# A change to a kernel

A Trainium2 kernel in raw Bass. Each change is traced through the code before it is run; then its result is given, and at the end why.

## The inputs

The reference program's inputs, by name, type and shape:

~~~text
L0_attn_x: float32 [8, 256, 128]
L0_attn_Wq: float32 [512, 128]
L0_attn_Wk: float32 [512, 128]
L0_attn_Wv: float32 [1024, 128]
L0_attn_Wg: float32 [1024, 128]
L0_attn_Wo: float32 [128, 1024]
L0_attn_gn_weight: float32 [1024]
L0_attn_gn_bias: float32 [1024]
L0_ffn_ln1_g: float32 [128]
L0_ffn_ln1_b: float32 [128]
L0_ffn_w_qkv: float32 [128, 384]
L0_ffn_b_qkv: float32 [384]
L0_ffn_w_o: float32 [128, 128]
L0_ffn_b_o: float32 [128]
L0_ffn_ln2_g: float32 [128]
L0_ffn_ln2_b: float32 [128]
L0_ffn_gate_w: float32 [128, 8]
L0_ffn_gate_b: float32 [8]
L0_ffn_W1: float32 [8, 128, 512]
L0_ffn_b1: float32 [8, 512]
L0_ffn_W2: float32 [8, 512, 128]
L0_ffn_b2: float32 [8, 128]
~~~

## The kernel

This version passes the check below. Parts that the changes do not touch are left out, as marked.

~~~python
from contextlib import ExitStack
import numpy as np
import concourse.bass as bass
from concourse import mybir
F32 = mybir.dt.float32
F32R = mybir.dt.float32r
U32 = mybir.dt.uint32
ALU = mybir.AluOpType
ACT = mybir.ActivationFunctionType
AX = mybir.AxisListType
P = 128
SEQ = 256
D = 128
CT = 4
CH = CT * P
CB = CH // SEQ
EPS = 1e-5
HA, DK = 16, 8
# ... lines 19 to 24 stand in the diff
        self.sem, self.per = sem, per
    def __call__(self, n, k):
        return n * self.per + k
def constants(NT):
    inv = (1.0 / np.float32(10000.0) ** (np.arange(0, DR, 2, dtype=np.float32) / np.float32(DR))).astype(np.float32)
    fr = np.arange(SEQ, dtype=np.float32)[:, None] * inv[None, :]
    emb = np.concatenate([fr, fr], -1)
    cos = np.tile(np.cos(emb).T, (2, 1)).astype(np.float32)
    sin = np.tile(np.sin(emb).T * np.where(np.arange(DR) < DR // 2, -1.0, 1.0)[:, None], (2, 1)).astype(np.float32)
    gamma = 1.0 - np.exp2(-5.0 - np.arange(HR, dtype=np.float64))
    s = np.arange(P)[:, None]
    dec = np.zeros((P, HR, 3 * P))
    for h in range(HR):
        rel = np.arange(P)[None, :] - s
        diag = np.where(rel >= 0, gamma[h] ** np.maximum(rel, 0), 0.0)
        dec[:, h, 0:P] = diag
# ... lines 41 to 53 stand in the diff
def laid_out(w):
    def strips(v):
        v = v.reshape(-1, GA, 4, 1, DK)
        return np.concatenate([v, v, v, np.zeros_like(v)], 3).reshape(-1, GA * P)
# ... lines 58 to 60 left out
    bqk = np.stack([strips(bias[k * D:(k + 1) * D]).reshape(GA, P).T for k in range(2)], 1)
# ... lines 62 to 76 left out
def build(nc, a, out):
    x_d = a["L0_attn_x"]
    NTOK = x_d.shape[0] * x_d.shape[1]
    NT = NTOK // P
    NCH = NTOK // CH
    ctx = ExitStack()
    scope = [ctx]
    with ctx:
        def sb(name, shape, dt=F32):
            return scope[0].enter_context(nc.sbuf_tensor(name, shape, dt))
        def sg(name, per):
            return Signal(ctx.enter_context(nc.semaphore(name)), per)
# ... lines 89 to 94 left out
        wkp = sb("wkp", [P, GA, 4, 4, DK])
        wo = sb("wo", [P, D])
        gate_w = sb("gate_w", [P, E])
        b2 = sb("b2", [E, D])
        bqk = sb("bqk", [P, 2, GA])
        bql = sb("bql", [P, 2, GA])
        bv_bc = sb("bv_bc", [P, D])
        bo_bc = sb("bo_bc", [P, D])
# ... lines 103 to 118 stand in the diff
        mv = sb("mv", [P, CT, 2])
        r1 = sb("r1", [P, CT])
        r12 = sb("r12", [P, CT])
        z = sb("z", [P, CT, D])
# ... lines 123 to 125 left out
        h2l = sb("h2l", [P, CH], F32R)
        hid = sb("hid", [P, 2, FT, CH])
        tmp = sb("tmp", [P, 2, CH])
        ew = sb("ew", [P, CT, E])
        xn = sb("xn", [P, CT, D])
        hT = sb("hT", [P, CH])
        tqk = sb("tqk", [P, 2, CH])
        hi = sb("hi", [P, 2, CH], F32R)
# ... lines 134 to 141 stand in the diff
        x1 = sb("x1", [P, CT, D])
        st2 = sb("st2", [P, CT, 6])
        mv2 = sb("mv2", [P, CT, 2])
        r2 = sb("r2", [P, CT])
# ... lines 146 to 152 left out
        ev = sb("ev", [P, CT])
        den = sb("den", [P, CT])
        gw1 = sb("gw1", [P, CT])
        gw2 = sb("gw2", [P, CT])
# ... lines 157 to 162 stand in the diff
        sc = sb("sc", [P, 2, 3 * P])
        ost = sb("ost", [P, 2, 2, 6])
        omv = sb("omv", [P, 2, 2, 2])
        ors = sb("ors", [P, 2, 3, 2])
        oh = sb("oh", [P, 2, 2, P])
        on = sb("on", [P, 2, SEQ])
        sg1 = sb("sg1", [P, HR, SEQ])
        zT = sb("zT", [P, SEQ])
        th = sb("th", [P, 2, 2 * SEQ])
        qkr = [sb("qr", [P, 2, 4, SEQ]), sb("kr", [P, 2, 4, SEQ])]
# ... lines 173 to 186 stand in the diff
            stat=8, rstd=1, z=4, chain_z=1).items()}
        r.update({k: sg("r_" + k, v) for k, v in dict(
            zTp=1, zT=1, qkp=4, qk=4, swap_q=64, swap_k=64, swap_sin=4, cos=4, rot=4, vp=4, vr=4, gp=4, th=4, sgT=4, scp=8, sc=8, op=8, ost=16, omv=16,
            chain=8, ors=8, shift=8, oh=16, ohTp=8, on=8, yT=8, wop=1, x_done=1).items()})
        swapped = r["swap_q"], r["swap_k"]
        stored = ctx.enter_context(nc.semaphore("stored"))
        passed = ctx.enter_context(nc.semaphore("passed"))
        x_flat = x_sb[:].rearrange("p n d -> p (n d)")
# ... lines 195 to 201 stand in the diff
            if rnd == 0:
                eng.pre(e, n0, 0)
            eng.turn(e, n0 - 1, -1, False, True, False)
            eng.steps(e, n0, 0, False, True)
            eng.turn(e, n0, 0, True, True, False)
            with e.Fori(1, NCH - 1) as c:
                eng.steps(e, c + n0, c, True, True)
                eng.turn(e, c + n0, c, True, True, True)
            last = n0 + NCH - 1
# ... lines 211 to 220 left out
        START, FILL = 2, 3
# ... lines 222 to 224 left out
            def fill(many):
                nonlocal piece
                for _ in range(many if on else 0):
                    do(piece)
                    piece += 1
# ... lines 230 to 269 left out
        class SpRet:
            @staticmethod
            def piece(e, s, c, bb, p, base=6):
                if p in (2, 4):
                    b = p // 2 - 1
                    e.wait_ge(r["qk"].sem, r["qk"](s, p))
                    for i in range(4):
                        lo, other = i * DR // 2, (i ^ 1) * DR // 2
                        e.dma_start(swap[lo:lo + DR // 2, b, :, :], qkr[b][other:other + DR // 2, bb, :, :]).then_inc(swapped[b].sem, 16)
# ... lines 279 to 284 left out
        def _(e):
            e.dma_start(x_sb[:, 0:CT, :], x_tok[:, 0:CT, :]).then_inc(ld["x0"], 16)
            for dst, src in (
                (ident[:], a["c_ident"]), (vec[:], a["vec"]), (wv[:], a["wv"]), (bqk[:], a["bqk"]), (bql[:], a["bql"]),
                (wqp[:].rearrange("p g j a k -> p (g j a k)"), a["wqp"]), (wkp[:].rearrange("p g j a k -> p (g j a k)"), a["wkp"]),
                (bv_bc[:], a["L0_ffn_b_qkv"][2 * D:3 * D].partition_broadcast(P)), (mask[:], a["c_mask"]),
            ):
# ... lines 292 to 298 stand in the diff
                e.dma_start(dst, src).then_inc(ld["late"], 16)
            e.dma_start(w1_in, a["w1"].rearrange("p x f -> p (x f)")).then_inc(ld["moe"], 16)
# ... lines 301 to 309 stand in the diff
                e.wait_ge(f["x_done"].sem, f["x_done"](c + NCH, 1))
                e.dma_start(out_tok[:, bass.ds(c * CT, CT), :], x_sb[:, bass.ds(c * CT, CT), :]).then_inc(stored, 16)
            e.wait_ge(stored, 16 * NCH)
        class PoolFfn:
            @staticmethod
            def pre(e, n, c):
                e.wait_ge(f["stat"].sem, f["stat"](n, 8))
                e.sem_inc(passed)
                e.tensor_scalar(ln_t[:, 0, :], mv[:, :, 1], 1.0, EPS, ALU.mult, ALU.add).then_inc(f["chain"].sem, 1)
                e.wait_ge(f["chain"].sem, f["chain"](n, 1))
                e.sem_inc(passed)
                e.tensor_tensor(r1[:], ln_t[:, 0, :], mhalf[:], ALU.pow).then_inc(f["chain"].sem, 1)
                e.wait_ge(f["chain"].sem, f["chain"](n, 2))
                e.sem_inc(passed)
                e.tensor_tensor(ln_t[:, 1, :], r1[:], r1[:], ALU.mult).then_inc(f["chain"].sem, 1)
                e.wait_ge(f["chain"].sem, f["chain"](n, 3))
                e.sem_inc(passed)
                e.tensor_tensor(ln_t[:, 2, :], ln_t[:, 1, :], mv[:, :, 1], ALU.mult).then_inc(f["chain"].sem, 1)
                e.wait_ge(f["chain"].sem, f["chain"](n, 4))
                e.sem_inc(passed)
                e.tensor_scalar(ln_t[:, 3, :], ln_t[:, 2, :], 1.0, EPS, ALU.mult, ALU.add).then_inc(f["chain"].sem, 1)
                e.wait_ge(f["chain"].sem, f["chain"](n, 5))
                e.sem_inc(passed)
                e.tensor_tensor(ln_t[:, 4, :], ln_t[:, 3, :], mhalf[:], ALU.pow).then_inc(f["chain"].sem, 1)
                e.wait_ge(f["chain"].sem, f["chain"](n, 6))
                e.sem_inc(passed)
                e.tensor_tensor(r12[:], r1[:], ln_t[:, 4, :], ALU.mult).then_inc(f["rstd"].sem, 1)
# ... lines 337 to 342 stand in the diff
                    e.sem_inc(passed)
                    e.tensor_scalar(ln_t[:, 5, :], mv2[:, :, 1], 1.0, EPS, ALU.mult, ALU.add).then_inc(f["chain2"].sem, 1)
                    e.wait_ge(f["chain2"].sem, f["chain2"](n, 1))
                    e.sem_inc(passed)
# ... lines 347 to 349 left out
            def piece(e, n, c, piece):
# ... lines 351 to 354 left out
                before = f["acc"] if x else f["acc0"]
                e.wait_ge(before.sem, before(n, x or 1))
                e.sem_inc(passed)
                xc = x_flat[:, bass.ds(c * CH, CH)]
                e.tensor_tensor(xc, xc, tmp[:, x % 2, :], ALU.add).then_inc((f["acc"] if x < E - 1 else f["x_done"]).sem, 1)
# ... lines 360 to 376 stand in the diff
                    PoolFfn.piece(e, n, c, piece)
        class PoolRet:
            @staticmethod
            def norm(e, c):
                e.wait_ge(r["stat"].sem, r["stat"](c, 8))
                e.sem_inc(passed)
                e.tensor_scalar(ln_t[:, 0, :], mv[:, :, 1], 1.0, EPS, ALU.mult, ALU.add).then_inc(r["chain_z"].sem, 1)
                e.wait_ge(r["chain_z"].sem, r["chain_z"](c, 1))
                e.sem_inc(passed)
                e.tensor_tensor(r1[:], ln_t[:, 0, :], mhalf[:], ALU.pow).then_inc(r["rstd"].sem, 1)
            @staticmethod
            def piece(e, s, c, bb, p, base=6):
                if p in SIN:
# ... lines 390 to 392 left out
                    e.tensor_tensor(part, part, cos[:].unsqueeze(1).broadcast_to([P, 2, SEQ]), ALU.mult).then_inc(r["cos"].sem, 1)
            @staticmethod
            def steps(e, c, steps, before, after):
                def group_rstd(u):
# ... lines 397 to 400 left out
                    e.tensor_scalar(ors[:, b, 0, :], omv[:, b, :, 1], 1.0, EPS, ALU.mult, ALU.add).then_inc(r["chain"].sem, 1)
                    e.wait_ge(r["chain"].sem, r["chain"](2 * c, u + 1))
                    e.sem_inc(passed)
                    e.tensor_tensor(ors[:, b, 1, :], ors[:, b, 0, :], mhalf[:, 0:2], ALU.pow).then_inc(r["ors"].sem, 1)
                def gate(u):
                    h, bb = u % HR, u // HR % 2
                    e.wait_ge(r["on"].sem, r["on"](2 * c, u + 1))
                    if h == 0:
                        e.wait_ge(r["sgT"].sem, r["sgT"](2 * c, 4 * (u // HR) + 4))
                    e.tensor_tensor(yT[:, bb, h, :], on[:, u % 2, :], sgT[bb][:, h, :], ALU.mult).then_inc(r["yT"].sem, 1)
                for u in steps:
                    if on_way(u - 4, before):
                        gate(u - 4)
                    planned(e, PoolRet, c, u, 0, before, after)
                    if on_way(u - 1, before):
                        group_rstd(u - 1)
                    planned(e, PoolRet, c, u, 1, before, after)
                    if u == 3 and after:
                        PoolRet.norm(e, c + 1)
                    if u == 3 and not after:
                        PoolFfn.pre(e, NCH, 0)
# ... lines 422 to 431 stand in the diff
                e.bn_stats(s_[:, t, :], src(t)).then_inc(sig.sem, 1)
            for t in range(CT):
                e.wait_ge(sig.sem, sig(n, t + 1))
                e.sem_inc(passed)
                e.bn_aggr(m_[:, t, :], s_[:, t, :]).then_inc(sig.sem, 1)
        class DveFfn:
# ... lines 438 to 441 left out
            def rows(e, n, c):
                e.wait_ge(f["stat"].sem, f["stat"](n, 8))
                e.wait_ge(f["rstd"].sem, f["rstd"](n, 1))
                for t in range(CT):
                    e.tensor_scalar(z[:, t, :], x_flat[:, bass.ds((c * CT + t) * D, D)], mv[:, t, 0:1], r12[:, t:t + 1],
                                    ALU.subtract, ALU.mult).then_inc(f["z"].sem, 1)
            @staticmethod
            def pre(e, n, c):
                DveFfn.stats(e, n, c)
                DveFfn.rows(e, n, c)
            @staticmethod
            def pack(e, n, i):
                e.wait_ge(f["hi"].sem, f["hi"](n, i + 1))
                e.wait_ge(f["tqk"].sem, f["tqk"](n, i + 1))
                e.scalar_tensor_tensor((kp if i % 2 else qp)[:, i // 2, :], hi[:, i % 2, :], mask[:, 1, i % 2:i % 2 + 1], tqk[:, i % 2, :],
                                       ALU.mult, ALU.add).then_inc(f["pack"].sem, 1)
# ... lines 458 to 470 stand in the diff
                                rec[:, s % 2, :, :].unsqueeze(3).broadcast_to([P, 2, 4, DK]), ALU.mult).then_inc(f["o_tm"].sem, 1)
            @staticmethod
            def biggest(e, n, s, pr, moe):
                e.wait_ge(f["s_ps"].sem, f["s_ps"](n, 2 * s + pr + 1))
                e.tensor_reduce(msp[:, s % 2, :, 64 * pr + AUG:64 * pr + AUG + 33:32].rearrange("p q j -> p j q"),
                                ps[:, score_banks(2 * s + pr, moe), :].rearrange("p j (q k) -> p j q k", q=2), AX.X, ALU.max, negate=True).then_inc(f["smax"].sem, 1)
            @staticmethod
            def piece(e, n, piece, alone=False):
# ... lines 479 to 482 left out
                if x == 0:
                    e.wait_ge(f["ew"].sem, f["ew"](n, 1))
                if x:
                    e.wait_ge(f["acc"].sem, f["acc"](n, max(x - 1, 1)))
                e.tensor_tensor(tmp[:, x % 2, :].rearrange("p (t d) -> p t d", d=D), ps[:, out_bank(x, alone), :].rearrange("p (t d) -> p t d", d=D),
                                ew[:, :, x:x + 1].broadcast_to([P, CT, D]), ALU.mult).then_inc(f["tmp"].sem, 1)
            @staticmethod
            def steps(e, n, c, moe, ahead):
                fill = filler(0, moe, lambda piece: DveFfn.piece(e, n - 1, piece))
                if not moe:
                    e.wait_ge(ld["x"], 16)
# ... lines 494 to 498 left out
                if not moe:
                    DveFfn.pack(e, n, 5)
                fill(START)
                for s in range(8):
                    bb, g = divmod(s, GA)
                    e.wait_ge(f["mTp"].sem, f["mTp"](n, s + 1))
                    e.tensor_tensor(qm[:, s % 2, :], ps[:, 5, 0:SEQ], qp[:, g, bb * SEQ:(bb + 1) * SEQ].bitcast(F32), ALU.add).then_inc(f["qm"].sem, 1)
                    if s < 7:
# ... lines 507 to 512 stand in the diff
                        DveFfn.pack(e, n, 6)
                        DveFfn.pack(e, n, 7)
                    if s == 0:
                        DveFfn.residual(e, n, c)
                    if ahead and s == 4:
                        DveFfn.stats(e, n + 1, c + 1)
                    if ahead and s == 6:
                        DveFfn.rows(e, n + 1, c + 1)
                    if not ahead and n < NCH:
                        if s == 4:
                            DveRet.stats(e, 0)
# ... lines 524 to 529 stand in the diff
                    if not moe and n == 0:
                        e.wait_ge(w1_high.sem, s + 1)
                        e.tensor_tensor(w1l[:, s, :], w1_in[:, s * FT * P:(s + 1) * FT * P], w1h[:, s, :].bitcast(F32), ALU.subtract).then_inc(w1_low.sem, 1)
            @staticmethod
            def turn(e, n, c, tail, head, moe):
                fill = filler(REST, moe, lambda piece: DveFfn.piece(e, n - 1, piece))
                def pack(*groups):
                    for i in groups if head else ():
# ... lines 538 to 547 stand in the diff
                    DveFfn.value_rows(e, n + 1, 2)
                if tail:
                    e.wait_ge(f["x1p"].sem, f["x1p"](n, 1))
                    e.wait_ge(f["xnb"].sem, f["xnb"](n, 1))
                    e.tensor_tensor(x1c, ps[:, 4, :], xn[:].rearrange("p t d -> p (t d)"), ALU.add).then_inc(f["x1"].sem, 1)
                    e.wait_ge(f["x1"].sem, f["x1"](n, 1))
                    norm_stats(e, n, lambda t: x1[:, t, :], st2, mv2, f["stat2"])
                pack(0, 1)
                fill(2)
                if tail:
                    e.wait_ge(f["stat2"].sem, f["stat2"](n, 8))
                    e.wait_ge(f["rstd2"].sem, f["rstd2"](n, 1))
                    for t in range(CT):
                        e.tensor_scalar(o_tm[:, t, :], x1[:, t, :], mv2[:, t, 0:1], r2[:, t:t + 1], ALU.subtract, ALU.mult).then_inc(f["z2"].sem, 1)
# ... lines 562 to 576 left out
                    e.tensor_tensor(h2l[:], h2n[:], h2h[:].bitcast(F32), ALU.subtract).then_inc(f["h2l"].sem, 1)
# ... lines 578 to 585 left out
                    e.wait_ge(f["ewn"].sem, f["ewn"](n, 1))
# ... lines 587 to 590 left out
                    e.tensor_copy(ew[:], ewn[:]).then_inc(f["ew"].sem, 1)
# ... lines 592 to 594 left out
                    e.tensor_scalar(xn[:, t, :], x_flat[:, bass.ds((c * CT + t) * D, D)], mv[:, t, 0:1], r1[:, t:t + 1], ALU.subtract, ALU.mult).then_inc(f["xn"].sem, 1)
# ... lines 596 to 624 left out
                e.tensor_tensor(ewn[:], ew_a[:], ew_b[:], ALU.add).then_inc(f["ewn"].sem, 1)
# ... lines 626 to 629 left out
        class DveRet:
# ... lines 631 to 636 left out
            def rows(e, c):
                e.wait_ge(r["stat"].sem, r["stat"](c, 8))
                e.wait_ge(r["rstd"].sem, r["rstd"](c, 1))
# ... lines 640 to 643 left out
            def piece(e, s, c, bb, p, base=6):
                bank = ps[:, base + p % 2, :]
# ... lines 646 to 656 left out
                    e.wait_ge(r["cos"].sem, r["cos"](s, 2 * b + i + 1))
                    e.tensor_tensor(part, part, swap[:, b, 2 * i:2 * i + 2, :], ALU.add).then_inc(r["rot"].sem, 1)
                if p in SILU:
                    i = SILU.index(p)
                    bank = ps[:, base + (9 + i) % 2, :]
# ... lines 662 to 664 left out
                if p == OUT[1]:
                    e.wait_ge(r["wop"].sem, r["wop"](s, 1))
                    xs = x_flat[:, bass.ds(s * (SEQ // P * D), SEQ // P * D)]
                    e.scalar_tensor_tensor(xs, ps[:, 5, 0:SEQ // P * D], 0.5, xs, ALU.mult, ALU.add).then_inc(r["x_done"].sem, 1)
            @staticmethod
            def steps(e, c, steps, before, after):
                def decayed(u):
                    e.wait_ge(r["scp"].sem, r["scp"](2 * c, u + 1))
                    wait_earlier(e, r["op"], 2 * c, u - 1)
                    e.tensor_tensor(sc[:, u % 2, :], ps[:, u % 2, 0:3 * P], decay[:, u % HR, :], ALU.mult).then_inc(r["sc"].sem, 1)
                def group_stats(u):
# ... lines 676 to 680 left out
                    for q in range(2):
                        e.wait_ge(r["ost"].sem, r["ost"](2 * c, 2 * u + q + 1))
                        e.sem_inc(passed)
                        e.bn_aggr(omv[:, b, q, :], ost[:, b, q, :]).then_inc(r["omv"].sem, 1)
                def group_shift(u):
# ... lines 686 to 691 stand in the diff
                    planned(e, DveRet, c, u, 0, before, after)
                    if on_way(u - 2, before):
                        group_shift(u - 2)
                    if on_way(u - 1, before):
                        group_stats(u - 1)
                    planned(e, DveRet, c, u, 1, before, after)
# ... lines 698 to 707 left out
        def _(e):
            e.wait_ge(ld["x0"], 16)
            run(e, DveFfn, DveRet)
        class ActFfn:
            @staticmethod
            def pre(e, n, c):
                pass
            @staticmethod
            def evac_out(e, n, s):
# ... lines 717 to 723 stand in the diff
                if x == E:
                    return
                e.wait_ge(f["zps"].sem, f["zps"](n, piece + 1))
                if k == 0 and x >= 2:
# ... lines 728 to 730 left out
            def steps(e, n, c, moe, ahead):
                fill = filler(0, moe, lambda piece: ActFfn.hidden(e, n - 1, piece))
                def grown(u):
                    e.wait_ge(f["st_ps"].sem, f["st_ps"](n, u + 1))
                    if u >= 2:
                        e.wait_ge(f["pv"].sem, f["pv"](n, u - 1))
                    e.activation(pt[:, u % 2, :, :], ps[:, 2:4, :], ACT.Exp, scale=float(DK) ** -0.5).then_inc(f["pexp"].sem, 1)
                fill(START)
# ... lines 739 to 753 stand in the diff
                def query_key(*groups):
                    for i in groups if head else ():
                        e.wait_ge(f["qkp"].sem, f["qkp"](n + 1, i + 1))
                        if i >= 2:
                            e.wait_ge(f["pack"].sem, f["pack"](n + 1, i - 1))
                        e.activation(hi[:, i % 2, :], ps[:, i % 4, :], ACT.Identity, bias=bqk[:, i % 2, i // 2:i // 2 + 1]).then_inc(f["hi"].sem, 1)
# ... lines 760 to 774 stand in the diff
                    e.wait_ge(f["h2Tp"].sem, f["h2Tp"](n, 1))
                    e.activation(h2n[:], ps[:, 5, :], ACT.Identity, scale=vec[:, G2:G2 + 1], bias=vec[:, L2B:L2B + 1]).then_inc(f["h2n"].sem, 1)
                query_key(4)
                fill(1)
                if tail:
# ... lines 780 to 782 left out
                if tail:
                    e.wait_ge(f["h2n"].sem, f["h2n"](n, 1))
                    e.activation(h2h[:], h2n[:], ACT.Identity).then_inc(f["h2h"].sem, 1)
                query_key(5, 6, 7)
                if tail:
                    e.wait_ge(f["ewTp"].sem, f["ewTp"](n, 1))
                    e.activation(ewT[:], ps[0:E, 5, :], ACT.Identity).then_inc(f["ewT"].sem, 1)
# ... lines 790 to 793 left out
        class ActRet:
            @staticmethod
            def piece(e, s, c, bb, p, base=6):
                bank = ps[:, base + p % 2, :]
                if p == 0:
                    e.wait_ge(r["zTp"].sem, r["zTp"](s, 1))
                    e.activation(zT[:], ps[:, 5, 0:SEQ], ACT.Identity).then_inc(r["zT"].sem, 1)
                if 1 <= p <= 4:
                    b, i = divmod(p - 1, 2)
                    e.wait_ge(r["qkp"].sem, r["qkp"](s, p))
# ... lines 804 to 809 stand in the diff
                    i = p - 9
                    e.wait_ge(r["gp"].sem, r["gp"](s, i + 1))
                    wait_earlier(e, r["sgT"], s, i - 1)
                    e.activation(th[:, i % 2, :], bank, ACT.Tanh, scale=0.5).then_inc(r["th"].sem, 1)
            @staticmethod
            def steps(e, c, steps, before, after):
# ... lines 816 to 838 left out
        def transposes(e, dst, src, sig):
            for t in range(CT):
                last = e.transpose(dst(t), src(t), ident[:])
            last.then_inc(sig.sem, 1)
        class PeFfn:
            @staticmethod
            def pre(e, n, c):
                pass
# ... lines 847 to 849 left out
                    e.wait_ge(f["tqk"].sem, f["tqk"](n, i - 3))
                wp = (wkp if i % 2 else wqp)[:, i // 2, :, :, :].rearrange("p j a k -> p (j a k)")
                e.matmul(ps[:, i % 4, :], wp, hT[:], start=True, stop=True).then_inc(f["qkp"].sem, 1)
            @staticmethod
            def value_rows(e, n, bank):
                for t in range(CT):
                    last = e.matmul(ps[:, bank, t * D:(t + 1) * D], hT[:, t * P:(t + 1) * P], wv[:], start=True, stop=True)
                last.then_inc(f["vps"].sem, 1)
            @staticmethod
            def scores(e, n, s, pr, moe):
                bb, g = divmod(s, GA)
# ... lines 861 to 863 left out
                    e.wait_ge(f["pack"].sem, f["pack"](n, 8))
                elif s < GA and pr == 0 and not moe:
                    e.wait_ge(f["pack"].sem, f["pack"](n, 2 * s + 2))
                if u == 2 and not moe:
                    e.wait_ge(f["tqk"].sem, f["tqk"](n, 6))
                if u:
                    e.wait_ge(f["smax"].sem, f["smax"](n, u if moe or u == 1 else u - 1))
                bank = ps[:, score_banks(u, moe), :]
                for q in range(2):
                    for jj in range(2):
                        j = 32 * (2 * pr + jj)
                        last = e.matmul(bank[:, jj, q * SEQ:(q + 1) * SEQ], qp[j:j + 32, g, lo + q * P:lo + (q + 1) * P],
                                        kp[j:j + 32, g, lo:lo + SEQ], start=True, stop=True)
                last.then_inc(f["s_ps"].sem, 1)
            @staticmethod
            def scores_t(e, n, s, pr):
                bb, g = divmod(s, GA)
                lo = bb * SEQ
                u = 2 * s + pr
                if u:
                    e.wait_ge(f["pexp"].sem, f["pexp"](n, u))
                else:
                    e.wait_ge(f["tqk"].sem, f["tqk"](n, 8))
                if pr == 0:
                    e.wait_ge(f["qm"].sem, f["qm"](n, s + 1))
                for q in range(2):
                    for jj in range(2):
                        j = 32 * (2 * pr + jj)
                        last = e.matmul(ps[:, 2 + jj, q * SEQ:(q + 1) * SEQ], kp[j:j + 32, g, lo + q * P:lo + (q + 1) * P],
                                        qm[j:j + 32, s % 2, :], start=True, stop=True)
                last.then_inc(f["st_ps"].sem, 1)
            @staticmethod
            def values(e, n, s, pr):
# ... lines 897 to 911 stand in the diff
                e.wait_ge(f["ou"].sem, f["ou"](n, s + 1))
# ... lines 913 to 919 stand in the diff
                x, k = divmod(piece, 4)
                if x < E:
                    if piece == 0:
                        e.wait_ge(f["h2l"].sem, f["h2l"](n, 1))
# ... lines 924 to 927 left out
                    parts = ((w1h, h2h), (w1l, h2h), (w1h, h2l))
                    for i, (w, h) in enumerate(parts):
                        last = e.matmul(ps[:, hidden_bank(piece, alone), :], w[:, x, k * P:(k + 1) * P], h[:], start=(i == 0), stop=(i == 2))
                    last.then_inc(f["zps"].sem, 1)
                if x:
                    if k == 0:
# ... lines 934 to 936 left out
                        else:
                            e.wait_ge(f["ew"].sem, f["ew"](n, 1))
                    for i in range(FT):
                        last = e.matmul(ps[:, out_bank(x - 1, alone), k * D:(k + 1) * D], hid[:, (x - 1) % 2, i, k * P:(k + 1) * P], w2[:, x - 1, i, :],
# ... lines 941 to 944 left out
            def steps(e, n, c, moe, ahead):
# ... lines 946 to 953 left out
                if not moe:
                    PeFfn.query_key(e, n, 6)
                    PeFfn.query_key(e, n, 7)
                    PeFfn.value_rows(e, n, 4)
                for s in range(8):
                    e.wait_ge(f["smax"].sem, f["smax"](n, 2 * s + 2))
                    if s >= 2:
                        e.wait_ge(f["o_tm"].sem, f["o_tm"](n, s - 1))
                    for q in range(2):
                        last = e.transpose(ps[:, 5, q * P:(q + 1) * P], msp[:, s % 2, q, :], ident[:])
                    last.then_inc(f["mTp"].sem, 1)
# ... lines 965 to 996 stand in the diff
                if head:
                    e.wait_ge(f["hT"].sem, f["hT"](n + 1, 1))
                if head and tail:
                    PeFfn.value_rows(e, n + 1, 2)
                if tail:
                    e.wait_ge(f["o_tm"].sem, f["o_tm"](n, 8))
# ... lines 1003 to 1015 stand in the diff
                fill(1)
                if tail:
                    e.wait_ge(f["z2"].sem, f["z2"](n, 4))
                    transposes(e, lambda t: ps[:, 5, t * P:(t + 1) * P], lambda t: o_tm[:, t, :], f["h2Tp"])
                query_key(4)
                if tail:
                    e.wait_ge(f["h2n"].sem, f["h2n"](n, 1))
                    for t in range(CT):
                        last = e.matmul(ps[:, 4, t * E:(t + 1) * E], h2n[:, t * P:(t + 1) * P], gate_w[:], start=True, stop=True)
                    last.then_inc(f["lgp"].sem, 1)
# ... lines 1026 to 1031 left out
                if tail:
                    e.wait_ge(f["ewn"].sem, f["ewn"](n, 1))
                    for t in range(CT):
                        last = e.transpose(ps[0:E, 5, t * P:(t + 1) * P], ewn[:, t, :], ident[:])
                    last.then_inc(f["ewTp"].sem, 1)
                fill(1)
                if tail:
                    e.wait_ge(f["ewT"].sem, f["ewT"](n, 1))
                    for t in range(CT):
                        last = e.matmul(ps[:, 4, t * D:(t + 1) * D], ewT[:, t * P:(t + 1) * P], b2[:], start=True, stop=True)
# ... lines 1042 to 1047 left out
        class PeRet:
# ... lines 1049 to 1053 left out
                    e.wait_ge(r["vr"].sem, r["vr"](s, p - 4))
# ... lines 1055 to 1057 left out
            def piece(e, s, c, bb, p, base=6):
                if p in OUT:
# ... lines 1060 to 1062 left out
                    for h in range(HR):
                        last = e.matmul(ps[:, 5, t * D:(t + 1) * D], yT[:, bb, h, t * P:(t + 1) * P], rwo[:, h, :], start=(h == 0), stop=(h == HR - 1))
# ... lines 1065 to 1069 left out
                bank = ps[:, base + p % 2, :]
# ... lines 1071 to 1076 left out
                if p == 0:
# ... lines 1078 to 1080 left out
                    for t in range(2):
                        last = e.transpose(ps[:, 5, t * P:(t + 1) * P], z[:, 2 * bb + t, :], ident[:])
                    last.then_inc(r["zTp"].sem, 1)
                elif p <= 4:
                    if p == 1:
                        e.wait_ge(r["zT"].sem, r["zT"](s, 1))
                    for k in range(2):
                        last = e.matmul(bank[:, k * SEQ:(k + 1) * SEQ], rw[:, 2 * (p - 1) + k, :], zT[:], start=True, stop=True)
                    last.then_inc(r["qkp"].sem, 1)
# ... lines 1090 to 1093 left out
                else:
                    for k in range(2):
                        last = e.matmul(bank[:, k * SEQ:(k + 1) * SEQ], rw[:, 16 + 2 * (p - 9) + k, :], zT[:], start=True, stop=True)
                    last.then_inc(r["gp"].sem, 1)
            @staticmethod
            def steps(e, c, steps, before, after):
                def scores(u):
                    h, bb = u % HR, u // HR % 2
# ... lines 1102 to 1108 left out
                def values(u):
                    h, bb, b = u % HR, u // HR % 2, u % 2
                    e.wait_ge(r["sc"].sem, r["sc"](2 * c, u + 1))
                    if h == 0:
                        e.wait_ge(r["vr"].sem, r["vr"](2 * c, 4 * (u // HR) + 4))
                    wait_earlier(e, r["oh"], 2 * c, 2 * u - 2)
                    v = [vr[:, bb, k, h * P:(h + 1) * P] for k in range(2)]
                    e.matmul(ps[:, 2 + b, 0:P], sc[:, b, 0:P], v[0], start=True, stop=True)
                    e.matmul(ps[:, 2 + b, P:2 * P], sc[:, b, P:2 * P], v[0], start=True, stop=False)
                    e.matmul(ps[:, 2 + b, P:2 * P], sc[:, b, 2 * P:3 * P], v[1], start=False, stop=True).then_inc(r["op"].sem, 1)
                def normed_t(u):
                    e.wait_ge(r["oh"].sem, r["oh"](2 * c, 2 * u + 2))
                    wait_earlier(e, r["on"], 2 * c, u)
                    for q in range(2):
                        last = e.transpose(ps[:, 4, q * P:(q + 1) * P], oh[:, u % 2, q, :], ident[:])
# ... lines 1124 to 1149 left out
~~~

## The check

Each version is built for the chip and then run in the instruction-level simulator with its race detector on. The run must end, and the outputs must be finite and agree with the reference within bounds. A version can fail by a data race, a semaphore race, a deadlock, NaN or inf, wrong values, a read of memory that it has not written, or a refusal by the build. The simulator fills memory that was never written with NaN and refuses most reads of bytes that still belong to an earlier tile.

## Change 1, to the kernel above

~~~diff
--- before.py
+++ after.py
@@ -19,6 +19,9 @@
 GA = 4
 E, FT = 8, 4
 HR, DR = 8, 64
+VW = 2 * DK + 1
+VAT = [sum(VW * (4 - i) for i in range(j)) for j in range(5)]
+VGR = VAT[4]
 AUG = 24
 class Signal:
     def __init__(self, sem, per):
@@ -41,13 +44,19 @@
         dec[:, h, P:2 * P] = gamma[h] ** (rel + P)
         dec[:, h, 2 * P:] = diag
     dec *= DR ** -0.5
+    fold = np.zeros((4 * VW, 4 * 2 * DK), np.float32)
+    for j in range(4):
+        for k in range(DK + 1):
+            fold[VW * (3 - j) + k, 2 * DK * j + k] = 1.0
+        for k in range(DK):
+            fold[VW * (3 - j) + DK + 1 + k, 2 * DK * j + k] = 1.0
     mask = np.zeros((P, 2, 2), np.float32)
     for j in range(4):
         mask[32 * j + 16:32 * j + 24, 0, 0] = 1.0
         mask[32 * j + 8:32 * j + 16, 0, 1] = 1.0
     mask[:, 1, :] = 1.0 - 2.0 * mask[:, 0, :]
     return {
-        "c_ident": np.eye(P, dtype=np.float32), "c_cos": cos, "c_sin": sin,
+        "c_ident": np.eye(P, dtype=np.float32), "c_cos": cos, "c_sin": sin, "c_fold": fold,
         "c_decay": dec.astype(np.float32).reshape(P, HR * 3 * P),
         "c_iota": np.tile(np.arange(E, dtype=np.float32), (P, 1)), "c_mask": mask,
     }
@@ -103,16 +112,18 @@
         gb_bc = sb("gb_bc", [P, E])
         vec = sb("vec", [P, 52])
         ident = sb("ident", [P, P])
+        fold = sb("fold", [4 * VW, 4 * 2 * DK])
         cos = sb("cos", [P, SEQ])
         sin = sb("sin", [P, SEQ])
-        decay = sb("decay", [P, HR, 3 * P])
         iota = sb("iota", [P, E])
         mask = sb("mask", [P, 2, 2])
         rw = sb("rw", [P, 24, P])
         rwo = sb("rwo", [P, HR, D])
         mhalf = sb("mhalf", [P, CT])
         B1, GNW, GNB, G1, L1B, G2, L2B = 0, 32, 40, 48, 49, 50, 51
-        vaug = sb("vaug", [P, CT, HA, 32])
+        vaug = sb("vaug", [P, CT, GA * VGR + 3 * VW], F32R)
+        vgroups = vaug[:, :, 0:GA * VGR].rearrange("p t (g k) -> p t g k", g=GA)
+        vcol = sb("vcol", [P, VGR])
         msp = sb("msp", [P, 2, 2, P])
         ln_t = sb("ln_t", [P, 6, CT])
         st = sb("st", [P, CT, 6])
@@ -134,8 +145,7 @@
         qp = sb("qp", [P, GA, CH], F32R)
         kp = sb("kp", [P, GA, CH], F32R)
         qm = sb("qm", [P, 2, SEQ], F32R)
-        pt = sb("pt", [P, 2, 2, 2 * SEQ])
-        ou = sb("ou", [P, 2, SEQ])
+        ou = sb("ou", [4 * VW, 2, SEQ])
         rec = sb("rec", [P, 2, 2, 4])
         o_tm = sb("o_tm", [P, CT, D])
         oT = sb("oT", [P, CH])
@@ -157,6 +167,9 @@
         ew_a = sb("ew_a", [P, CT, E])
         ew_b = sb("ew_b", [P, CT, E])
         ewn = sb("ewn", [P, CT, E])
+        pt = sb("pt", [P, 2, 2, 2 * SEQ])
+        ph = sb("ph", [P, 2, 2, 2 * SEQ], F32R)
+        pl = sb("pl", [P, 2, 2, 2 * SEQ], F32R)
         ffn_only.close()
         scope[0] = ctx
         yT = sb("yT", [P, 2, HR, SEQ])
@@ -173,14 +186,15 @@
         swap = sb("swap", [P, 2, 4, SEQ])
         vr = sb("vr", [P, 2, 2, HR * P])
         sgT = [sb("sg0", [P, HR, SEQ]), sg1]
+        decay = sb("decay", [P, HR, 3 * P])
         ps = ctx.enter_context(nc.psum_tensor("ps", [P, 8, 512], F32))
-        ld = {k: ctx.enter_context(nc.semaphore("ld_" + k)) for k in ("x0", "x", "w", "late", "moe", "r")}
+        ld = {k: ctx.enter_context(nc.semaphore("ld_" + k)) for k in ("x0", "x", "w", "late", "moe", "r", "decay")}
         zeroed = sg("zeroed", 0)
         w1_high = sg("w1_high", 0)
         w1_low = sg("w1_low", 0)
         f = {k: sg("f_" + k, v) for k, v in dict(
-            stat=8, rstd=1, xn=4, z=4, xnb=1, hTp=1, hT=1, qkp=8, tqk=8, hi=8, pack=8, vps=1, vaug=1,
-            s_ps=16, smax=16, mTp=8, qm=8, st_ps=16, pexp=16, pv=16, ou=8, oqp=8, rec=8, o_tm=8, oTp=1, oT=1,
+            stat=8, rstd=1, xn=4, z=4, xnb=1, hTp=1, hT=1, qkp=8, tqk=8, hi=8, pack=8, vps=1, vaug=4,
+            s_ps=16, smax=16, mTp=8, qm=8, st_ps=16, pexp=16, phigh=16, plow=16, vrow=1, vhigh=4, pv=16, ou=8, oqp=8, rec=8, o_tm=8, oTp=1, oT=1,
             x1p=1, x1=1, stat2=8, rstd2=1, z2=4, h2Tp=1, h2n=1, h2h=1, h2l=1, lgp=1, lg=1, top=4, tix=4, dv=2, ev=1, gw=3, ewab=8,
             ewn=1, ew=1, ewTp=1, ewT=1, half=1, b2p=1, acc0=1, zps=32, hid=32, outp=8, tmp=8, acc=7, x_done=1, chain=6, chain2=1).items()}
         r = {k: sg("r_" + k, v) for k, v in dict(
@@ -195,7 +209,7 @@
         x_tok = x_d.rearrange("b (t p) d -> p (b t) d", p=P)
         w1_in = hid[:].rearrange("p b k t -> p (b k t)")
         out_tok = out.rearrange("b (t p) d -> p (b t) d", p=P)
-        NLD_W, NLD_LATE, NLD_MOE, NLD_R = 9, 6, 2, 5
+        NLD_W, NLD_LATE, NLD_MOE, NLD_R = 9, 7, 2, 4
         block = ctx.enter_context(nc.Block())
         def run_ffn(e, eng, rnd):
             n0 = rnd * NCH
@@ -292,7 +306,7 @@
                 e.dma_start(dst, src).then_inc(ld["w"], 16)
             e.dma_start(x_sb[:, CT:, :], x_tok[:, CT:, :]).then_inc(ld["x"], 16)
             for dst, src in (
-                (iota[:], a["c_iota"]), (wo[:], a["L0_ffn_w_o"]), (gate_w[:], a["L0_ffn_gate_w"]),
+                (iota[:], a["c_iota"]), (wo[:], a["L0_ffn_w_o"]), (fold[:], a["c_fold"]), (gate_w[:], a["L0_ffn_gate_w"]),
                 (bo_bc[:], a["L0_ffn_b_o"].partition_broadcast(P)), (gb_bc[:], a["L0_ffn_gate_b"].partition_broadcast(P)),
                 (b2[:], a["L0_ffn_b2"]),
             ):
@@ -301,9 +315,10 @@
             e.dma_start(w2[:], a["w2"]).then_inc(ld["moe"], 16)
             e.dma_start(rw[:], a["rw"]).then_inc(ld["r"], 16)
             e.dma_start(rwo[:], a["rwo"]).then_inc(ld["r"], 16)
-            e.dma_start(decay[:], a["c_decay"].rearrange("p (h k) -> p h k", h=HR)).then_inc(ld["r"], 16)
             e.dma_start(cos[:], a["c_cos"]).then_inc(ld["r"], 16)
             e.dma_start(sin[:], a["c_sin"]).then_inc(ld["r"], 16)
+            e.wait_ge(f["pv"].sem, f["pv"](NCH - 1, 16))
+            e.dma_start(decay[:], a["c_decay"].rearrange("p (h k) -> p h k", h=HR)).then_inc(ld["decay"], 16)
             start_ret(e, SpRet)
             run_ret(e, SpRet)
             with e.Fori(0, NCH) as c:
@@ -337,6 +352,8 @@
             @staticmethod
             def turn(e, n, c, tail, head, moe):
                 fill = filler(REST, moe, lambda piece: PoolFfn.piece(e, n - 1, c - 1, piece))
+                if tail:
+                    PoolFfn.high(e, n, 15)
                 fill(3)
                 if tail:
                     e.wait_ge(f["stat2"].sem, f["stat2"](n, 8))
@@ -360,17 +377,27 @@
             @staticmethod
             def steps(e, n, c, moe, ahead):
                 fill = filler(0, moe, lambda piece: PoolFfn.piece(e, n - 1, c - 1, piece))
-                fill(START + FILL)
-                if not moe:
-                    e.wait_ge(ld["late"], 16 * NLD_LATE)
-                e.wait_ge(f["xn"].sem, f["xn"](n, 4))
-                e.tensor_tensor(xn[:], xn[:], bo_bc[:].unsqueeze(1).broadcast_to([P, CT, D]), ALU.add).then_inc(f["xnb"].sem, 1)
-                fill(4 * FILL)
-                if ahead:
-                    PoolFfn.pre(e, n + 1, c + 1)
-                elif n < NCH:
-                    PoolRet.norm(e, 0)
-                fill(3 * FILL)
+                fill(START)
+                for s in range(8):
+                    if s:
+                        PoolFfn.high(e, n, 2 * s - 1)
+                    if s == 1:
+                        if not moe:
+                            e.wait_ge(ld["late"], 16 * NLD_LATE)
+                        e.wait_ge(f["xn"].sem, f["xn"](n, 4))
+                        e.tensor_tensor(xn[:], xn[:], bo_bc[:].unsqueeze(1).broadcast_to([P, CT, D]), ALU.add).then_inc(f["xnb"].sem, 1)
+                    fill(FILL - 1)
+                    PoolFfn.high(e, n, 2 * s)
+                    fill(1)
+                    if s == 5 and ahead:
+                        PoolFfn.pre(e, n + 1, c + 1)
+                    elif s == 5 and n < NCH:
+                        PoolRet.norm(e, 0)
+            @staticmethod
+            def high(e, n, u):
+                e.wait_ge(f["pexp"].sem, f["pexp"](n, u + 1))
+                e.sem_inc(passed)
+                e.tensor_copy(ph[:, u % 2, :, :], pt[:, u % 2, :, :]).then_inc(f["phigh"].sem, 1)
             @staticmethod
             def experts(e, n, c):
                 for piece in range(PIECES):
@@ -422,10 +449,16 @@
         @block.gpsimd
         def _(e):
             e.memset(mhalf[:], -0.5).then_inc(zeroed.sem, 1)
-            e.memset(vaug[:], 0.0).then_inc(zeroed.sem, 1)
+            e.memset(vcol[:], 0.0).then_inc(zeroed.sem, 1)
             e.memset(msp[:], 0.0).then_inc(zeroed.sem, 1)
             e.wait_ge(zeroed.sem, 3)
-            e.memset(vaug[:, :, :, DK:DK + 1], 1.0).then_inc(zeroed.sem, 1)
+            for j in range(4):
+                one = VAT[j + 1] - DK - 1
+                e.memset(vcol[:, one:one + 1], 1.0).then_inc(zeroed.sem, 1)
+            e.wait_ge(zeroed.sem, 7)
+            for t in range(CT):
+                e.tensor_copy(vgroups[:, t, :, :], vcol[:].unsqueeze(1).broadcast_to([P, GA, VGR])).then_inc(zeroed.sem, 1)
+            e.tensor_copy(vaug[:, :, GA * VGR:], vcol[:, 0:3 * VW].unsqueeze(1).broadcast_to([P, CT, 3 * VW])).then_inc(zeroed.sem, 1)
             run(e, PoolFfn, PoolRet)
         def norm_stats(e, n, src, s_, m_, sig):
             for t in range(CT):
@@ -458,13 +491,26 @@
             @staticmethod
             def value_rows(e, n, bank):
                 e.wait_ge(f["vps"].sem, f["vps"](n, 1))
-                e.tensor_tensor(vaug[:, :, :, 0:DK], ps[:, bank, :].rearrange("p (t h k) -> p t h k", t=CT, k=DK),
-                                bv_bc[:].rearrange("p (h k) -> p h k", k=DK).unsqueeze(1).broadcast_to([P, CT, HA, DK]), ALU.add).then_inc(f["vaug"].sem, 1)
+                e.tensor_tensor(z[:], ps[:, bank, :].rearrange("p (t d) -> p t d", t=CT),
+                                bv_bc[:].unsqueeze(1).broadcast_to([P, CT, D]), ALU.add).then_inc(f["vrow"].sem, 1)
+                v = z[:].rearrange("p t (g j k) -> p t g j k", j=4, k=DK)
+                e.wait_ge(f["vrow"].sem, f["vrow"](n, 1))
+                e.sem_inc(passed)
+                for j in range(4):
+                    e.tensor_copy(vgroups[:, :, :, VAT[j + 1] - VW:VAT[j + 1] - VW + DK], v[:, :, :, j, :]).then_inc(f["vhigh"].sem, 1)
+                e.wait_ge(f["vhigh"].sem, f["vhigh"](n, 4))
+                for j in range(4):
+                    e.tensor_tensor(vgroups[:, :, :, VAT[j + 1] - DK:VAT[j + 1]], v[:, :, :, j, :],
+                                    vgroups[:, :, :, VAT[j + 1] - VW:VAT[j + 1] - VW + DK].bitcast(F32), ALU.subtract).then_inc(f["vaug"].sem, 1)
+            @staticmethod
+            def low(e, n, u):
+                e.wait_ge(f["phigh"].sem, f["phigh"](n, u + 1))
+                e.tensor_tensor(pl[:, u % 2, :, :], pt[:, u % 2, :, :], ph[:, u % 2, :, :].bitcast(F32), ALU.subtract).then_inc(f["plow"].sem, 1)
             @staticmethod
             def weigh(e, n, s):
                 bb, g = divmod(s, GA)
                 e.wait_ge(f["oqp"].sem, f["oqp"](n, s + 1))
-                o = ps[:, 5, 0:SEQ].rearrange("p (q j k) -> p q j k", q=2, k=32)
+                o = ps[:, 5, 0:P].rearrange("p (q j k) -> p q j k", q=2, j=4)
                 e.reciprocal(rec[:, s % 2, :, :], o[:, :, :, DK]).then_inc(f["rec"].sem, 1)
                 e.wait_ge(f["rec"].sem, f["rec"](n, s + 1))
                 e.tensor_tensor(o_tm[:, 2 * bb:2 * bb + 2, 32 * g:32 * g + 32].rearrange("p q (j k) -> p q j k", k=DK), o[:, :, :, 0:DK],
@@ -507,6 +553,8 @@
                         DveFfn.biggest(e, n, s + 1, 0, moe)
                     if s == 0 and not moe:
                         DveFfn.value_rows(e, n, 4)
+                    if s:
+                        DveFfn.low(e, n, 2 * s - 1)
                     if s < 7:
                         DveFfn.biggest(e, n, s + 1, 1, moe)
                     if s == 1 and not moe:
@@ -524,6 +572,7 @@
                         if s == 6:
                             DveRet.rows(e, 0)
                     fill(FILL - 1)
+                    DveFfn.low(e, n, 2 * s)
                     if s:
                         DveFfn.weigh(e, n, s - 1)
                     fill(1)
@@ -538,10 +587,11 @@
                         DveFfn.pack(e, n + 1, i)
                 if not tail:
                     e.wait_ge(ld["w"], 16 * NLD_W)
-                    e.wait_ge(zeroed.sem, 4)
+                    e.wait_ge(zeroed.sem, 12)
                 xc = x_flat[:, bass.ds(c * CH, CH)] if tail else None
                 x1c = x1[:].rearrange("p t d -> p (t d)")
                 if tail:
+                    DveFfn.low(e, n, 15)
                     DveFfn.weigh(e, n, 7)
                 fill(1)
                 if head and tail:
@@ -686,6 +736,8 @@
                     b = u % 2
                     e.wait_ge(r["ors"].sem, r["ors"](2 * c, u + 1))
                     e.scalar_tensor_tensor(ors[:, b, 2, :], omv[:, b, :, 0], -1.0, ors[:, b, 1, :], ALU.mult, ALU.mult).then_inc(r["shift"].sem, 1)
+                if not before:
+                    e.wait_ge(ld["decay"], 16)
                 for u in steps:
                     if on_way(u, before):
                         decayed(u)
@@ -717,7 +769,7 @@
                 e.wait_ge(f["pv"].sem, f["pv"](n, 2 * s + 2))
                 if s >= 2:
                     e.wait_ge(f["oqp"].sem, f["oqp"](n, s - 1))
-                e.activation(ou[:, s % 2, :], ps[:, 4, 0:SEQ], ACT.Identity).then_inc(f["ou"].sem, 1)
+                e.activation(ou[:, s % 2, :], ps[0:4 * VW, 4, 0:SEQ], ACT.Identity).then_inc(f["ou"].sem, 1)
             @staticmethod
             def hidden(e, n, piece, alone=False):
                 x, k = divmod(piece, 4)
@@ -739,15 +791,14 @@
                 for s in range(8):
                     fill(1)
                     grown(2 * s)
+                    fill(1)
                     if s:
                         ActFfn.evac_out(e, n, s - 1)
-                    fill(1)
                     grown(2 * s + 1)
                     fill(FILL - 2)
                     if not moe and n == 0:
                         e.wait_ge(ld["moe"], 16 * NLD_MOE)
                         e.activation(w1h[:, s, :], w1_in[:, s * FT * P:(s + 1) * FT * P], ACT.Identity).then_inc(w1_high.sem, 1)
-                ActFfn.evac_out(e, n, 7)
             @staticmethod
             def turn(e, n, c, tail, head, moe):
                 fill = filler(REST, moe, lambda piece: ActFfn.hidden(e, n - 1, piece))
@@ -760,15 +811,18 @@
                         e.activation(tqk[:, i % 2, :], ps[:, i % 4, :], ACT.Identity, scale=mask[:, 0, i % 2:i % 2 + 1], bias=bql[:, i % 2, i // 2:i // 2 + 1]).then_inc(f["tqk"].sem, 1)
                 if not tail:
                     e.wait_ge(ld["w"], 16 * NLD_W)
+                fill(1)
                 if head:
                     e.wait_ge(f["hTp"].sem, f["hTp"](n + 1, 1))
                     e.activation(hT[:], ps[:, 3, :], ACT.Identity, scale=vec[:, G1:G1 + 1], bias=vec[:, L1B:L1B + 1]).then_inc(f["hT"].sem, 1)
+                if tail:
+                    ActFfn.evac_out(e, n, 7)
                 fill(1)
                 if tail:
                     e.wait_ge(f["oTp"].sem, f["oTp"](n, 1))
                     e.activation(oT[:], ps[:, 5, :], ACT.Identity).then_inc(f["oT"].sem, 1)
                 query_key(0, 1)
-                fill(2)
+                fill(1)
                 query_key(2, 3)
                 fill(1)
                 if tail:
@@ -804,6 +858,8 @@
                     e.activation(qkr[b][:, bb, 2 * i:2 * i + 2, :], bank.rearrange("p (h t) -> p h t", h=2), ACT.Identity).then_inc(r["qk"].sem, 1)
                 if 5 <= p <= 8:
                     i = p - 5
+                    if p == 5 and base == 2:
+                        e.wait_ge(f["ew"].sem, f["ew"](NCH - 1, 1))
                     e.wait_ge(r["vp"].sem, r["vp"](s, i + 1))
                     e.activation(vr[:, bb, i // 2, (i % 2) * 512:(i % 2 + 1) * 512], bank, ACT.Identity).then_inc(r["vr"].sem, 1)
                 if 9 <= p <= 12:
@@ -897,15 +953,17 @@
                 bb, g = divmod(s, GA)
                 u = 2 * s + pr
                 if u == 0:
-                    e.wait_ge(f["vaug"].sem, f["vaug"](n, 1))
-                e.wait_ge(f["pexp"].sem, f["pexp"](n, u + 1))
+                    e.wait_ge(f["vaug"].sem, f["vaug"](n, 4))
+                e.wait_ge(f["plow"].sem, f["plow"](n, u + 1))
                 if pr == 0 and s:
                     e.wait_ge(f["ou"].sem, f["ou"](n, s))
                 for jj in range(2):
                     j = 2 * pr + jj
-                    for k in range(2):
-                        last = e.matmul(ps[32 * j:32 * j + 32, 4, 0:SEQ], vaug[:, 2 * bb + k, 4 * g + j, :], pt[:, u % 2, jj, k * SEQ:(k + 1) * SEQ],
-                                        start=(k == 0), stop=(k == 1), tile_position=(0, 32 * j))
+                    parts = [p[:, u % 2, jj, k * SEQ:(k + 1) * SEQ] for p in (ph, pl) for k in range(2)]
+                    for i, p in enumerate(parts):
+                        at, rows = g * VGR + VAT[j], VW * (4 - j if j < 3 else 4)
+                        last = e.matmul(ps[0:rows, 4, 0:SEQ], vaug[:, 2 * bb + i % 2, at:at + rows], p,
+                                        start=(j == 0 and i == 0), stop=(j == 3 and i == 3))
                 last.then_inc(f["pv"].sem, 1)
             @staticmethod
             def out_t(e, n, s):
@@ -913,7 +971,7 @@
                 if s == 7:
                     e.wait_ge(f["o_tm"].sem, f["o_tm"](n, 7))
                 for q in range(2):
-                    last = e.transpose(ps[:, 5, q * P:(q + 1) * P], ou[:, s % 2, q * P:(q + 1) * P], ident[:])
+                    last = e.matmul(ps[:, 5, q * P // 2:(q + 1) * P // 2], ou[:, s % 2, q * P:(q + 1) * P], fold[:], start=True, stop=True)
                 last.then_inc(f["oqp"].sem, 1)
             @staticmethod
             def expert_piece(e, n, piece, alone=False):
@@ -965,32 +1023,39 @@
                     if s < 7:
                         PeFfn.scores(e, n, s + 1, 0, moe)
                     fill(1)
+                    if s:
+                        PeFfn.values(e, n, s - 1, 0)
                     PeFfn.scores_t(e, n, s, 0)
-                    if s:
-                        PeFfn.values(e, n, s - 1, 1)
                     if s < 7:
                         PeFfn.scores(e, n, s + 1, 1, moe)
                     fill(1)
+                    if s:
+                        PeFfn.values(e, n, s - 1, 1)
                     PeFfn.scores_t(e, n, s, 1)
-                    fill(FILL - 3)
+                    fill(FILL - 2)
+                    if s == 1 and not moe:
+                        e.wait_ge(ld["late"], 16 * NLD_LATE)
                     if s:
                         PeFfn.out_t(e, n, s - 1)
-                    PeFfn.values(e, n, s, 0)
-                    fill(1)
-                PeFfn.values(e, n, 7, 1)
+                PeFfn.values(e, n, 7, 0)
             @staticmethod
             def turn(e, n, c, tail, head, moe):
                 fill = filler(REST, moe, lambda piece: PeFfn.expert_piece(e, n - 1, piece))
                 def query_key(*groups):
                     for i in groups if head else ():
                         if i == 2 and tail:
-                            e.wait_ge(f["vaug"].sem, f["vaug"](n + 1, 1))
+                            e.wait_ge(f["vaug"].sem, f["vaug"](n + 1, 4))
                         PeFfn.query_key(e, n + 1, i)
                 if not tail:
                     e.wait_ge(ld["w"], 16 * NLD_W)
+                fill(1)
+                if tail:
+                    e.wait_ge(f["pexp"].sem, f["pexp"](n, 16))
                 if head:
                     e.wait_ge(f["z"].sem, f["z"](n + 1, 4))
                     transposes(e, lambda t: ps[:, 3, t * P:(t + 1) * P], lambda t: z[:, t, :], f["hTp"])
+                if tail:
+                    PeFfn.values(e, n, 7, 1)
                 fill(1)
                 if tail:
                     PeFfn.out_t(e, n, 7)
@@ -1003,13 +1068,12 @@
                     transposes(e, lambda t: ps[:, 5, t * P:(t + 1) * P], lambda t: o_tm[:, t, :], f["oTp"])
                 query_key(0)
                 if tail:
-                    e.wait_ge(ld["late"], 16 * NLD_LATE)
                     e.wait_ge(f["oT"].sem, f["oT"](n, 1))
                     for t in range(CT):
                         last = e.matmul(ps[:, 4, t * D:(t + 1) * D], oT[:, t * P:(t + 1) * P], wo[:], start=True, stop=True)
                     last.then_inc(f["x1p"].sem, 1)
                 query_key(1)
-                fill(2)
+                fill(1)
                 query_key(2, 3)
                 if not tail:
                     return
~~~

### Trace

1. Hunks in order.
 - Constants: `VW`=17, `VAT`=[0,68,119,153,170], `VGR`=170; a `fold` array [68,64], exported as `c_fold`.
 - Buffers: `fold`, `vcol` [P,170] and `vaug` [P,4,731] F32R. `decay` moves to the end of the retention buffers. `ou` becomes [68,2,256]. `pt` moves, and `ph`/`pl` are added at the end of the ffn scope.
 - Semaphores: `ld["decay"]`, `phigh`, `plow`, `vrow`, `vhigh`; `vaug` goes to 4 per n.
 - Loads: late 7, r 4, and `decay` behind a `pv` wait.
 - Pool: `high`, re-spaced fills, new setup of `vaug`.
 - DVE: `value_rows` through `z`, `low`, `weigh` at 16 columns per head, `zeroed` wait 12, `decay` wait.
 - ACT: `evac_out` moved and cut to 68 rows; an `ew` wait at p==5.
 - PE: `values` as F32R sums into bank 4, `out_t` as a matmul with `fold`, new order in `steps` and `turn`.

2. Layout. Head j owns columns VAT[j]..VAT[j+1], with its 17 live columns last. j=0 uses 68 rows, live at 51..67; j=1 uses 51, live at 34..50; j=2 uses 34, live at 17..33. j=3 takes 68 columns from 153: live rows are 0..16, and the other 51 are the next group's first 51. Are those zero? In j=0 only columns 51..67 are ever written by DVE, and for g=3 the 51 tail columns are copied from `vcol[:, 0:3 * VW]`, whose first one sits at 59. They are zero. The last column read is 510+153+68=731, exactly the width.

3. `fold[VW * (3 - j) + k, 2 * DK * j + k]` puts value and denominator at 16j+0..8 and adds the low rows onto 0..7. `out_t` writes 64 columns per q, and `weigh` reads `ps[:, 5, 0:P]` as q=2, j=4, k=16 with the denominator at k=8. This matches. K is 68 on both operands, both F32.

4. Accumulation in bank 4. `start=(j == 0 and i == 0)` covers rows 0..67, which is quadrants 0 to 2, and every later matmul stays within them. The group stays open from pr=0 to pr=1. Between them on PE come `scores_t` (banks 2,3), scores and a fill piece. The old order also ran a fill with bank 4 half finished. The bank functions are not printed. The next start at (s,0) waits `ou(n,s)`, so evacuation of the previous sum is over.

5. Setup counts. `zeroed`: 3 memsets, 4 ones (7), 4 copies (11), tail (12). Pool waits 3 and 7; DVE waits 12 before touching `vaug`. PE reads only after `vaug(n,4)`, so the zero and one columns are written too.

6. `value_rows` writes `z`. Could PE still be reading `z` for `hTp`? `vps` is incremented after the wait on `hT`, which ACT makes after `hTp`; closed. RAW is covered by `vrow` 1 and `vhigh` 4. `rows(n+1)` rewrites `z` at s=6, after DVE has waited `oqp` in `weigh`, which PE raises behind its wait for `vaug(n,4)`. The old `vaug` is last read by values(7,1), which precedes `value_rows(n+1, 2)` on PE, and matmuls complete in order. `vgroups` slices have three free dims (t, g, k); the Trainium skill's DVE page describes `tensor_tensor` as taking three 3-D patterns, with partitions counted separately, so the operand fits.

7. Slots of `pt`, `ph`, `pl`. For u>=2, `grown(u)` waits `pv(u-1)`, which is unit u-2. That unit waited `plow(u-1)`, hence `low(u-2)` and `high(u-2)` have read `pt`. `high(u)` follows `pexp(u+1)`, and `low(u)` follows `phigh(u+1)`, so both inherit it. For u=0,1 of the next n, `st_ps` comes after values(7,1) on PE.

8. Wait cycle at s=1, moe. PE: mTp(1), scores(2,0), fill, values(0,0) needing plow 1 (DVE iteration 0), scores_t(1,0), scores(2,1), fill, values(0,1) needing plow 2. DVE iteration 1 issues `low(1)` after biggest(2,0), whose scores are already issued. `high(1)` needs pexp 2 from ACT iteration 0. Then scores_t(1,1) needs pexp 3, i.e. grown(2), placed before `evac_out(0)`; out_t(0) needs ou 1, from evac after pv 2. `weigh(0)` needs oqp 1. No cycle. A middle trip s=4 shifts all counts alike. Last trip: values(7,0) needs plow 15 = low(14), in DVE iteration 7.

9. Bank 5: out_t(s-1) follows scores_t(s,0), which waited `qm(n, s+1)`; mTp(s+1) waits `o_tm(n, s)`. Closed.

10. Turn. PE: fill piece 26, pexp 16, transposes to bank 3 (grown(15) has read 2 and 3), values(7,1) on plow 16, fill 27, out_t(7). Pool issues high(15) first, DVE low(15) first; ACT piece 26, `hT`, evac(7). Pieces 26 and 27 have k=2,3, so no k==0 wait falls before `out_t(7)`. Fill totals are unchanged: 2+24 in steps, and one piece merely moves in each turn. Pool `pre` now ends s=5; DVE stats come at s=4 and rows at s=6, so order holds. The bank 4 write of `x1p` follows ou 8.

11. Loads. Late has seven entries. PE waits late at s==1 when not moe, before the first `out_t` and before `wo`. r has four entries, and decay counts 16 alone.

12. Overlay, with B unseen bytes before `h2l`. Ffn: `x1` at B+59584, small buffers to about B+66850, then `pt`, `ph`, `pl` with `pl` from about B+83200. Retention: `swap` 53440, `vr` 61632–78016, `sg0` –86208, `decay` –98496. `decay` thus meets `pl`, or `ph` too if B is large; the last reads of both end by `pv(NCH - 1, 16)`, which SP waits for. Round 1 writes `pl` after `phigh`, Pool being past its gates, and these follow, through PE and ACT, DVE's reads of `decay`.

13. `vr` with bb=0 now lies on `ewn` and perhaps `x1`. ew_a/ew_b end at `ewn`, which PE awaited. The copy to `ew` is closed by `e.wait_ge(f["ew"].sem, f["ew"](NCH - 1, 1))`. Is `x1` read after that, for acc0? Those lines are left out; this stays open. `swap` meets `qm`, `ou`, `rec`, `o_tm` and `oT`, all finished before PE reaches `zTp`.

14. Space: persistent storage changes by +3504+680+256-12288 = -7848 and the retention overlay grows by 12288, a net of about +4.4 KiB. `x_sb` and the weights are unseen, so no total can be formed.

15. Weighing: no printed line yields a race, a cycle, a bad index or a wrong sum. The riskiest new access is `vr` over the shifted ffn tail, closed for `ewn` by the `ew` wait; unseen `x1` readers and space are the residue. The forecast is a pass.

Verdict before the run: it passes the check (chance of passing: 76 in 100).

### Result

The version passed the check.

## Why change 1 passed

A near version failed with a data race:

~~~text
RaceCondition: Single-core race (core 0)
WRITE(vr) without proper synchronization with prior op READ(ewn) which is DVE instruction #560, but this WRITE is only synchronized with DVE instructions through #557.
Prior Instruction I-2729 : DVE TensorCopy out=[dt.float32@ew_set:[[32, 128], [1, 32]]] in=[dt.float32@ewn_set:[[32, 128], [1, 32]]]  update:S[f_ew]++1
Current Instruction I-5603 : ACT Activation wait:S[r_vp]>=4 out=[dt.float32@vr_set+1536:[[4096, 128], [1, 512]]] in=[dt.float32@ps_set+1024:[[4096, 128], [1, 512]], 0, 1, 0] func=ActivationFunctionType.Identity  update:S[r_vr]++1
~~~

From that version to this one:

~~~diff
--- before.py
+++ after.py
@@ -860,5 +860,5 @@
                     i = p - 5
                     if p == 5 and base == 2:
-                        e.wait_ge(f["h2l"].sem, f["h2l"](NCH - 1, 1))
+                        e.wait_ge(f["ew"].sem, f["ew"](NCH - 1, 1))
                     e.wait_ge(r["vp"].sem, r["vp"](s, i + 1))
                     e.activation(vr[:, bb, i // 2, (i % 2) * 512:(i % 2 + 1) * 512], bank, ACT.Identity).then_inc(r["vr"].sem, 1)
~~~

The easiest place to break is the shared space under `vr`. The change takes `pt = sb("pt", [P, 2, 2, 2 * SEQ])`, 8192 bytes per partition, from before `ou` and puts it after `ewn`. Counted from the start of the shared space, `ewn` therefore sits 8192 bytes lower, while `vr` stays put because `decay` goes behind `sgT`.

The message places the clash in the 512-word (one-bank) write at `vr_set+1536`, which by the index is bb=0, i=3. Counted back 8192 bytes (2048 words), `ewn` formerly lay under the bb=1 half. That half is likely written later, in the next sequence.

The last reader of `ewn` is the DVE copy `e.tensor_copy(ew[:], ewn[:]).then_inc(f["ew"].sem, 1)`. In the near version ACT waited on `h2l`, which an earlier DVE instruction raises. The message says the write was synchronized only through #557, while the read is #560. Here ACT runs `e.wait_ge(f["ew"].sem, f["ew"](NCH - 1, 1))`, an increment attached to that very copy.

The rule that decides is the message's: a write to bytes that another engine read earlier needs a wait that covers that read. The Trainium skill's PSUM page adds that an update attached to an engine instruction fires on its completion. A simulator pass does not settle behaviour on a chip.

The trace in hindsight. The forecast was right. Step 13 decided it: it found `vr` with bb=0 on `ewn` and closed it with the `ew` wait, the same pair that the near version's message names.

Step 13 is incomplete. With the message's offset and step 12's sizes, taking both overlays to share a start, B is roughly 0.9 to 3.1 thousand bytes. The head of `pt` may then also lie under the bb=0 half. Step 14's net is 4440 bytes, which is about 4.3 KiB and not 4.4; nothing rests on it.

The `x1` readers, the space total and B rested on left-out lines. The result settles the space, and in the simulator the `x1` order. Step 10's piece numbers use the printed fills, 2+24, and an unseen filler. Step 6's claim that partitions are counted separately was a guess, and the build accepted the operand.

To carry over. When a buffer is moved within a scope whose bytes another phase reuses, recompute which later buffer lies over each shifted neighbour, and check, where the last reader is a compute instruction and no drain or barrier stands between, that the first overwriting engine waits, directly or through other engines, on the increment of the last reader or of a later compute instruction of that reader's queue, not only on that of an earlier one.
